# A change to a kernel

A Trainium2 kernel in Tile for eight cores. Each change is traced through the code before it is run; then its result is given, and at the end why.

## The inputs

From the reference program:

~~~python
kernel_name = 'mk_seq_postln_d1_jaxref_r4_11ae71'
~~~

The reference program's inputs, by name, type and shape, before any split over the cores:

~~~text
L0_attn_x: bfloat16 [4, 2048, 256]
L0_attn_wq: bfloat16 [256, 256]
L0_attn_bq: bfloat16 [256]
L0_attn_wk: bfloat16 [256, 256]
L0_attn_bk: bfloat16 [256]
L0_attn_wv: bfloat16 [256, 256]
L0_attn_bv: bfloat16 [256]
L0_attn_wo: bfloat16 [256, 256]
L0_attn_bo: bfloat16 [256]
L0_ffn_W_r: bfloat16 [256, 256]
L0_ffn_W_k: bfloat16 [256, 256]
L0_ffn_W_v: bfloat16 [256, 256]
L0_ffn_mu_r: bfloat16 [256]
L0_ffn_mu_k: bfloat16 [256]
~~~

## The kernel

This version passes the check below.

~~~python
import numpy as np
import ml_dtypes
import concourse.bass as bass
from concourse import mybir
from concourse.kernels.custom_comms.operand import get_peer_info
from concourse.libnrt import ArmIdentity
BF = mybir.dt.bfloat16
F32 = mybir.dt.float32
ALU = mybir.AluOpType
ACTF = mybir.ActivationFunctionType
SHIFT = 80.0
S_TOP = 4 * (SHIFT + 75.0)
NW = 8
VD = 17
def input_shard_spec():
    return {"L0_attn_x": (("core_a", "core_b"), None, None)}
def _consts():
    inwin = np.zeros((128, 32), np.float32)
    for j in range(32):
        for g in range(32):
            if j // 4 == g // 4:
                inwin[j, g] = inwin[64 + j, g] = 1
    rmask = np.ones((128, 9 * 8), np.float32)
    for w in range(8):
        rmask[:, w * 8 + w] = 0
    p = np.arange(128)
    mE = ((p // 16) % 2 == 0).astype(np.float32)[:, None]
    parts = dict(ident=np.eye(128, dtype=np.float32), mE=mE, mO=1 - mE, inwin=inwin, rmask=rmask)
    off, cols, arrs = {}, 0, []
    for k, v in parts.items():
        off[k] = (cols, v.shape[1])
        cols += v.shape[1]
        arrs.append(v)
    sel = np.zeros((64, 1024), np.float32)
    for w in range(NW):
        for a in range(4):
            sel[w * 4 + a, w * 128 + 32 * a] = 1
        sel[32 + w, w * 128:(w + 1) * 128] = 1
    bf = ml_dtypes.bfloat16
    glob = np.arange(128) % 32 == 0
    mk = np.zeros((128, NW, 192), np.float32)
    mk[:, :, 0:128] = 1 + (glob[:, None] & glob[None, :])[:, None, :]
    for w in range(NW):
        mk[:, w, 128:] = glob[:, None]
        mk[:, w, 128 + 4 * w:132 + 4 * w] = 0
    return np.concatenate(arrs, 1).astype(bf), off, sel.astype(bf), mk.reshape(128, -1).astype(bf)
DUE0, PERIOD = 30.0, 2.6
VERBOSE = False
RZ_MIN = 1e-30
class Sched:
    def __init__(self, psum):
        self.ops, self.by, self.psum, self.due = [], {}, psum, {}
    def op(self, name, engs, fn, deps=(), alloc=None, frees=None, ready=0.0, due=None):
        assert name not in self.by, name
        o = dict(name=name, engs=engs, fn=fn, deps=list(deps), alloc=alloc, frees=frees, ready=ready, due=due)
        self.ops.append(o)
        self.by[name] = o
    def run(self):
        order, pending = [], {o["name"]: o for o in self.ops}
        succ = {o["name"]: [] for o in self.ops}
        for o in self.ops:
            for d in o["deps"]:
                succ[d].append(o["name"])
        lst = {}
        def late(n):
            if n not in lst:
                o = self.by[n]
                t = 1e6 if o["due"] is None else o["due"]
                hop = 0.2 if "PE" in o["engs"] else 0.12
                for s in succ[n]:
                    t = min(t, late(s) - hop)
                lst[n] = t - min(o["engs"].values())
            return lst[n]
        for o in self.ops:
            late(o["name"])
        users = {}
        for o in self.ops:
            if o["frees"]:
                users[o["frees"]] = users.get(o["frees"], 0) + 1
        bufs = {k: [0.0] * n for k, n in self.psum.items()}
        held, done, free_at, t = {}, {}, {}, 0.0
        engines = sorted({e for o in self.ops for e in o["engs"]})
        while pending:
            nxt, started = 1e9, False
            ready = []
            for o in pending.values():
                if any(d not in done for d in o["deps"]):
                    continue
                tr = max([o["ready"]] + [done[d][0] + (0.2 if done[d][1] == "PE" else 0.12) for d in o["deps"]])
                if o["alloc"]:
                    if not bufs[o["alloc"]]:
                        continue
                    tr = max(tr, min(bufs[o["alloc"]]) + 0.1)
                if tr > t + 1e-9:
                    nxt = min(nxt, tr)
                else:
                    ready.append(o)
            ready.sort(key=lambda o: lst[o["name"]])
            for o in ready:
                idle = [e for e in o["engs"] if free_at.get(e, 0.0) <= t + 1e-9]
                if not idle:
                    nxt = min(nxt, min(free_at[e] for e in o["engs"]))
                    continue
                if o["alloc"] and not (bufs[o["alloc"]] and min(bufs[o["alloc"]]) + 0.1 <= t + 1e-9):
                    continue
                e = min(idle, key=lambda e: o["engs"][e])
                quick = min(o["engs"], key=lambda e: max(free_at.get(e, 0.0), t) + o["engs"][e])
                if quick != e:
                    nxt = min(nxt, free_at[quick])
                    continue
                if e == "PE" and o["alloc"]:
                    o["gap"] = t - max(free_at.get(e, 0.0), min(bufs[o["alloc"]]) + 0.1)
                end = t + o["engs"][e]
                free_at[e] = end
                done[o["name"]] = (end, e)
                order.append((t, e, o))
                del pending[o["name"]]
                started = True
                if o["alloc"]:
                    b = min(bufs[o["alloc"]])
                    bufs[o["alloc"]].remove(b)
                    held[o["name"]] = [o["alloc"], users[o["name"]], 0.0]
                if o["frees"]:
                    f = held[o["frees"]]
                    f[1] -= 1
                    f[2] = max(f[2], end)
                    if f[1] == 0:
                        bufs[f[0]].append(f[2])
            if not started:
                assert nxt < 1e9, list(pending)[:5]
                t = nxt
        self.done = done
        self.span = max(v[0] for v in done.values())
        return order
def kernel(tc, ins, outs):
    nc = tc.nc
    out = outs[0]
    x = ins["L0_attn_x"].rearrange("b s c -> (b s) c")
    cpack, coff, sel_np, mk_np = _consts()
    cdram = nc.inline_tensor(cpack)
    seldram = nc.inline_tensor(sel_np)
    mkdram = nc.inline_tensor(mk_np)
    hsel_np = np.zeros((8, 8, 2), np.float32)
    for c in range(8):
        if c % 2 == 1:
            hsel_np[c, c - 1, :] = 1
    hsel_dram = nc.inline_tensor(hsel_np.astype(ml_dtypes.bfloat16).reshape(64, 2))
    with (
        tc.sbuf_pool(name="cst", bufs=1) as cst,
        tc.sbuf_pool(name="wk", bufs=3) as wk,
        tc.psum_pool(name="ps_s", bufs=1) as ps_s,
        tc.psum_pool(name="ps_m", bufs=4) as ps_m,
    ):
        T = {"warm": 0}
        def mtile(shape, name, dt=F32):
            full = ps_m.tile([128, 512], dt, name=name, tag="m")
            for _ in range(T["warm"]):
                nc.tensor.matmul(full[:, 0:256], lhsT=ones[:, 0:128], rhs=ones[:], start=True, stop=True,
                                 skip_group_check=True)
            T["warm"] = 0
            n = int(np.prod(shape[1:]))
            v = full[0:shape[0], 0:n]
            if len(shape) == 3:
                v = v.rearrange("p (a b) -> p a b", a=shape[1])
            elif len(shape) == 4:
                v = v.rearrange("p (a b c) -> p a b c", a=shape[1], b=shape[2])
            return v
        C = cst.tile([128, cpack.shape[1]], BF, name="C")
        nc.scalar.dma_start(out=C[:], in_=cdram[:, :])
        def cc_(k):
            o, n = coff[k]
            return C[:, o:o + n]
        ident = cc_("ident")
        wnat = {k: cst.tile([128, 2, 256], BF, name="n_" + k) for k in ["wq", "wk", "wv", "wo", "W_r", "W_k", "W_v"]}
        def wload(eng, k):
            src = ins["L0_attn_" + k] if k[0] == "w" else ins["L0_ffn_" + k]
            eng.dma_start(out=wnat[k][:], in_=src.rearrange("(h p) c -> p h c", p=128))
        wload(nc.scalar, "wq")
        wload(nc.scalar, "wk")
        nshift = cst.tile([128, 1], F32, name="nshift")
        nc.vector.memset(nshift[:], -SHIFT)
        stop_ = cst.tile([128, 1], F32, name="stop")
        nc.vector.memset(stop_[:], S_TOP)
        ntop = cst.tile([128, 1], F32, name="ntop")
        nc.vector.memset(ntop[:], 0.25 * S_TOP - SHIFT)
        nhalf = cst.tile([128, 1], F32, name="nhalf")
        nc.vector.memset(nhalf[:], -0.5)
        scr = cst.tile([128, 1], F32, name="scr")
        nc.scalar.activation(scr[:], nshift[:], ACTF.Exp)
        ones = cst.tile([128, 256], BF, name="ones")
        nc.vector.memset(ones[:], 1.0)
        BR = cst.tile([128, 2, 256], BF, name="BR")
        nc.gpsimd.memset(BR[:], 0.0)
        nc.gpsimd.dma_start(out=BR[0:1, 1, :], in_=ins["L0_attn_bk"][None, :])
        nc.gpsimd.dma_start(out=BR[0:1, 0, :], in_=ins["L0_attn_bq"][None, :])
        BR2 = cst.tile([128, 4, 256], BF, name="BR2")
        nc.vector.memset(BR2[:], 0.0)
        for i, k in enumerate(["L0_ffn_mu_r", "L0_ffn_mu_k", "L0_attn_bv", "L0_attn_bo"]):
            nc.gpsimd.dma_start(out=BR2[0:1, i, :], in_=ins[k][None, :])
        pid = nc.sync.partition_id()
        own = (pid % 2) * 1024
        oth = 1024 - (pid % 2) * 1024
        xo = cst.tile([128, NW, 256], BF, name="xo")
        xt_ = cst.tile([128, NW, 256], BF, name="xt_")
        xg = cst.tile([64, 256], BF, name="xg")
        hsel = cst.tile([8, 2], BF, name="hsel")
        SEL = cst.tile([128, 1024], BF, name="SEL")
        def xload(w0, n):
            nc.sync.dma_start(
                out=xo[:, w0:w0 + n, :],
                in_=x[bass.ds(own + 128 * w0, 128 * n), :].rearrange("(w p) c -> p w c", p=128))
        xload(6, 2)
        xload(4, 2)
        wload(nc.sync, "wv")
        nc.sync.dma_start(out=xg[0:32, :], in_=x[bass.ds(own, 1024), :].rearrange("(g s) c -> g s c", s=32)[:, 0, :])
        nc.sync.dma_start(out=xg[32:64, :], in_=x[bass.ds(oth, 1024), :].rearrange("(g s) c -> g s c", s=32)[:, 0, :])
        xload(0, 4)
        nc.sync.dma_start(out=xt_[:], in_=x[bass.ds(oth, 1024), :].rearrange("(w p) c -> p w c", p=128))
        nc.sync.dma_start(out=SEL[0:64, :], in_=seldram[:, :])
        wload(nc.sync, "wo")
        wload(nc.sync, "W_k")
        wload(nc.sync, "W_r")
        wload(nc.sync, "W_v")
        nc.sync.dma_start(out=hsel[:], in_=hsel_dram[bass.ds(pid * 8, 8), :])
        mEf = cst.tile([128, 2], F32, name="mEf")
        o0 = coff["mE"][0]
        nc.vector.tensor_copy(mEf[:], C[:, o0:o0 + 2])
        v17 = cst.tile([128, NW, 16, VD], BF, name="v17")
        nc.vector.memset(v17[:, :, :, 16:17], 1.0)
        vg = cst.tile([128, 16, VD], BF, name="vg")
        nc.gpsimd.memset(vg[:, :, 16:17], 1.0)
        FIX = cst.tile([128, 16, VD], BF, name="FIX")
        nc.vector.memset(FIX[:], 0.0)
        e0 = float(np.exp(-SHIFT))
        nc.vector.memset(FIX[32:40, :, 16:17], 1920.0 * e0)
        nc.gpsimd.memset(SEL[64:128, :], 0.0)
        BP = cst.tile([128, 256], BF, name="BP")
        nc.vector.memset(BP[:], 0.0)
        def copy(eng, dst, src):
            if eng == "ACT":
                nc.scalar.copy(dst, src)
            else:
                nc.vector.tensor_copy(dst, src)
        def scaled(eng, dst, src, col):
            if eng == "ACT":
                nc.scalar.activation(dst, src, ACTF.Copy, scale=col)
            else:
                nc.vector.tensor_scalar(dst, src, col, None, ALU.mult)
        S = Sched({"m": 4, "s": 1})
        op = S.op
        EV512 = {"ACT": 0.478, "DVE": 0.598}
        EVP512 = {"ACT": 0.571, "DVE": 0.658}
        EV256 = {"ACT": 0.264, "DVE": 0.331}
        EVP256 = {"ACT": 0.357, "DVE": 0.391}
        def ev(name, src, dst, dur=EV512, deps=()):
            op(name, dur, lambda e: copy(e, dst, T[src][:]), [src, *deps], frees=src)
        WT = {k: cst.tile([128, 2, 256], BF, name="T_" + k)
              for k in ("wq", "wk", "wv", "wo", "W_k", "W_r", "W_kA", "W_kB", "W_rA", "W_rB", "W_v")}
        def wtrans(k, ready):
            def f(e):
                if k == "wq":
                    T["warm"] = 9
                pt = T["t_" + k] = mtile([128, 2, 256], "wt")
                for kc in range(2):
                    for oh in range(2):
                        nc.tensor.matmul(pt[:, kc, oh * 128:(oh + 1) * 128],
                                         lhsT=wnat[k][:, oh, kc * 128:(kc + 1) * 128], rhs=ident,
                                         start=True, stop=True)
            op("t_" + k, {"PE": 0.27 if k != "wq" else 0.43}, f, alloc="m", ready=ready)
        for k, rdy in (("wq", 2.7), ("wk", 3.2), ("wv", 5.0), ("wo", 8.5)):
            wtrans(k, rdy)
            ev("T_" + k, "t_" + k, WT[k][:])
        def mu_cols(e):
            pvc = T["muc"] = mtile([128, 8], "pvc")
            for i in range(3):
                for hf in range(2):
                    nc.tensor.matmul(pvc[:, 2 * i + hf:2 * i + hf + 1], lhsT=BR2[:, i, hf * 128:(hf + 1) * 128],
                                     rhs=ident[:, 0:1], start=True, stop=True)
        muc = cst.tile([128, 2, 2, 2], F32, name="muc")
        bvc = cst.tile([128, 2], BF, name="bvc")
        def mu_ev(e):
            pvc = T["muc"]
            nc.vector.tensor_copy(muc[:, 0].rearrange("p a b -> p (a b)"), pvc[:, 0:4])
            nc.vector.tensor_scalar(muc[:, 1].rearrange("p a b -> p (a b)"), pvc[:, 0:4], -1.0, 1.0,
                                    ALU.mult, ALU.add)
            nc.vector.tensor_copy(bvc[:], pvc[:, 4:6])
        op("muc", {"PE": 0.3}, mu_cols, alloc="m", ready=8.0)
        op("muE", {"DVE": 0.3}, mu_ev, ["muc"], frees="muc")
        def bias_out(e):
            pbp = T["pbp"] = mtile([1, 256], "pbp")
            for kc in range(2):
                nc.tensor.matmul(pbp[:], lhsT=bvc[:, kc:kc + 1], rhs=WT["wo"][:, kc, :], start=(kc == 0), stop=False)
            nc.tensor.matmul(pbp[:], lhsT=ident[:, 0:1], rhs=BR2[:, 3, :], start=False, stop=True)
        op("pbp", {"PE": 0.45}, bias_out, ["muE", "T_wo"], alloc="m")
        ev("BP", "pbp", BP[0:1, :], EV256)
        for k, mi, rdy in (("W_k", 1, 9.0), ("W_r", 0, 9.5)):
            wtrans(k, rdy)
            ev("T_" + k, "t_" + k, WT[k][:])
            for ab, n in ((0, "A"), (1, "B")):
                for kc in range(2):
                    op(f"T_{k}{n}{kc}", {"DVE": 0.2, "Pool": 0.89},
                       lambda e, k=k, n=n, kc=kc, ab=ab, mi=mi: (nc.gpsimd if e == "Pool" else nc.vector).tensor_scalar(
                           WT[k + n][:, kc, :], WT[k][:, kc, :], muc[:, ab, mi, kc:kc + 1], None, ALU.mult),
                       ["T_" + k, "muE"])
        wtrans("W_v", 10.0)
        op("T_W_v", EV512, lambda e: (
            nc.scalar.activation(WT["W_v"][:], T["t_W_v"][:], ACTF.Copy, scale=0.5) if e == "ACT" else
            nc.vector.tensor_scalar(WT["W_v"][:], T["t_W_v"][:], 0.5, None, ALU.mult)), ["t_W_v"], frees="t_W_v")
        KD = [f"T_W_k{n}{kc}" for n in "AB" for kc in range(2)]
        RD = [f"T_W_r{n}{kc}" for n in "AB" for kc in range(2)]
        xT = cst.tile([128, 2, 1024], BF, name="xT")
        qT = cst.tile([128, 2, 1024], BF, name="qT")
        kM = [cst.tile([128, 2, 1024], BF, name="kE"), cst.tile([128, 2, 1024], BF, name="kO")]
        kF = cst.tile([128, 2, 768], BF, name="kF")
        def proj(key, wname, bi, rhs_of, n):
            p = T[key] = mtile([128, 2, n], "pp")
            for t in range(2):
                nc.tensor.matmul(p[:, t, :], lhsT=BR[:, bi, t * 128:(t + 1) * 128], rhs=ones[:, 0:n],
                                 start=True, stop=False)
                for kc in range(2):
                    nc.tensor.matmul(p[:, t, :], lhsT=WT[wname][:, kc, t * 128:(t + 1) * 128], rhs=rhs_of(kc),
                                     start=False, stop=(kc == 1))
        for pc, rdy in ((3, 3.6), (2, 4.1), (1, 6.0), (0, 6.0)):
            tk = slice(pc * 256, pc * 256 + 256)
            def xtr(e, pc=pc):
                pt = T[f"x{pc}"] = mtile([128, 2, 256], "xt")
                for i in range(2):
                    for kc in range(2):
                        nc.tensor.matmul(pt[:, kc, i * 128:(i + 1) * 128],
                                         lhsT=xo[:, 2 * pc + i, kc * 128:(kc + 1) * 128], rhs=ident,
                                         start=True, stop=True)
            op(f"x{pc}", {"PE": 0.3}, xtr, alloc="m", ready=rdy)
            ev(f"X{pc}", f"x{pc}", xT[:, :, tk])
            op(f"q{pc}", {"PE": 0.68}, lambda e, pc=pc, tk=tk: proj(f"q{pc}", "wq", 0, lambda kc: xT[:, kc, tk], 256),
               [f"X{pc}", "T_wq"], alloc="m", ready=4.5)
            ev(f"Q{pc}", f"q{pc}", qT[:, :, tk])
            op(f"k{pc}", {"PE": 0.7}, lambda e, pc=pc, tk=tk: proj(f"k{pc}", "wk", 1, lambda kc: xT[:, kc, tk], 256),
               [f"X{pc}", "T_wk"], alloc="m", ready=4.5)
            if pc != 3:
                ev(f"KF{pc}", f"k{pc}", kF[:, :, tk])
            for i in range(2):
                if pc == 3:
                    op(f"K{pc}{i}", EVP512, lambda e, pc=pc, tk=tk, i=i: scaled(
                        e, kM[i][:, :, tk], T[f"k{pc}"][:], mEf[:, i:i + 1]), [f"k{pc}"], frees=f"k{pc}")
                else:
                    op(f"K{pc}{i}", {"DVE": 0.26, "Pool": 1.53}, lambda e, pc=pc, tk=tk, i=i: (
                        nc.gpsimd if e == "Pool" else nc.vector).tensor_scalar(
                            kM[i][:, :, tk], kF[:, :, tk], mEf[:, i:i + 1], None, ALU.mult), [f"KF{pc}"])
            def pv(e, pc=pc):
                p = T[f"v{pc}"] = mtile([128, 2, 16, 16], "pv")
                for i in range(2):
                    w = pc * 2 + i
                    for kc in range(2):
                        nc.tensor.matmul(p[:, i], lhsT=xT[:, kc, w * 128:(w + 1) * 128], rhs=WT["wv"][:, kc, :],
                                         start=(kc == 0), stop=(kc == 1))
            op(f"v{pc}", {"PE": 0.46}, pv, [f"X{pc}", "T_wv"], alloc="m")
            ev(f"V{pc}", f"v{pc}", v17[:, 2 * pc:2 * pc + 2, :, 0:16])
        xgT = cst.tile([128, 2, 2, 64], BF, name="xgT")
        kgM = [cst.tile([128, 2, 64], BF, name="kgE"), cst.tile([128, 2, 64], BF, name="kgO")]
        qg = cst.tile([128, 2, 32], BF, name="qg")
        TB = cst.tile([128, 2, 2, 4, 32], F32, name="TB")
        EB = cst.tile([128, 2, 2, 4, 32], F32, name="EB")
        DG = cst.tile([128, 2, 4, 32], BF, name="DG")
        xrT = cst.tile([128, 2, 8], BF, name="xrT")
        def g_x(e):
            pg = T["gx"] = mtile([128, 4, 64], "pg")
            for kc in range(2):
                for d in range(2):
                    nc.tensor.matmul(pg[:, 2 * kc + d, :], lhsT=xg[:, kc * 128:(kc + 1) * 128],
                                     rhs=ident[0:64, 0:64], start=True, stop=True)
        SM = {"ACT": 0.25, "DVE": 0.2}
        op("gx", {"PE": 0.25}, g_x, alloc="m", ready=5.3)
        op("GX", EV256, lambda e: copy(e, xgT[:].rearrange("p a b c -> p (a b) c"), T["gx"][:]), ["gx"], frees="gx")
        op("gk", {"PE": 0.25}, lambda e: proj("gk", "wk", 1, lambda kc: xgT[:, kc, 0, :], 64), ["GX", "T_wk"], alloc="m")
        for i in range(2):
            op(f"GK{i}", {"ACT": 0.3, "DVE": 0.26}, lambda e, i=i: scaled(e, kgM[i][:], T["gk"][:], mEf[:, i:i + 1]),
               ["gk"], frees="gk")
        op("gq", {"PE": 0.2}, lambda e: proj("gq", "wq", 0, lambda kc: xgT[:, kc, 0, 0:32], 32), ["GX", "T_wq"],
           alloc="m")
        ev("GQ", "gq", qg[:], {"ACT": 0.12, "DVE": 0.13})
        def g_v(e):
            p = T["gv"] = mtile([128, 16, 16], "pgv")
            for kc in range(2):
                nc.tensor.matmul(p[:], lhsT=xgT[:, kc].rearrange("p a b -> p (a b)"), rhs=WT["wv"][:, kc, :],
                                 start=(kc == 0), stop=(kc == 1))
        op("gv", {"PE": 0.25}, g_v, ["GX", "T_wv"], alloc="m")
        ev("GV", "gv", vg[:, :, 0:16], EV256)
        oi = coff["inwin"][0]
        inw = C[:, oi:oi + 32].unsqueeze(1).unsqueeze(1).to_broadcast([128, 2, 4, 32])
        def g_s(e):
            sg = T["gs"] = ps_s.tile([128, 4, 4, 128], F32, name="sg", tag="s")
            for c in range(2):
                for t in range(2):
                    for e2 in range(2):
                        for jj in range(2):
                            j = 2 * c + jj
                            nc.tensor.matmul(
                                sg[64 * c:64 * c + 64, jj, 2 * t + e2, 0:32],
                                lhsT=kgM[e2][32 * j:32 * j + 32, t, :],
                                rhs=qg[32 * j:32 * j + 32, t, :], start=True, stop=True)
        def g_tb(e):
            sgv = T["gs"][:, 0:2, :, 0:32]
            nc.vector.tensor_tensor(TB[:, 1], sgv, inw, ALU.mult)
            nc.vector.tensor_tensor(TB[:, 0], sgv, TB[:, 1], ALU.add)
            nc.vector.tensor_scalar(TB[:], TB[:], S_TOP, None, ALU.min)
        op("gs", {"PE": 0.25}, g_s, ["GQ", "GK0", "GK1"], alloc="s")
        op("gt", {"DVE": 1.1}, g_tb, ["gs"], frees="gs")
        op("ge", {"ACT": 0.55}, lambda e: nc.scalar.activation(EB[:], TB[:], ACTF.Exp, bias=nshift[:], scale=0.25),
           ["gt"])
        op("gd", {"DVE": 0.35, "Pool": 0.65}, lambda e: (nc.gpsimd if e == "Pool" else nc.vector).tensor_tensor(
            DG[:].rearrange("p a b c -> p (a b c)"), EB[:, 0].rearrange("p a b c -> p (a b c)"),
            EB[:, 1].rearrange("p a b c -> p (a b c)"), ALU.subtract), ["ge"])
        def g_o(e):
            OG = T["go"] = ps_s.tile([128, 4, 512], F32, name="OG", tag="s")
            for t in range(2):
                for e2 in range(2):
                    for jj in range(2):
                        for c in range(2):
                            h = 8 * t + 2 * (2 * c + jj) + e2
                            k = (2 * t + jj) * 2 + e2
                            nc.tensor.matmul(OG[0:32, c, k * VD:(k + 1) * VD], lhsT=DG[64 * c:64 * c + 64, jj, 2 * t + e2, :],
                                             rhs=vg[64 * c:64 * c + 64, h, :], start=True, stop=True)
        op("go", {"PE": 0.28}, g_o, ["gd", "GV"], alloc="s")
        op("GO", {"ACT": 0.3, "DVE": 0.37}, lambda e: [copy(
            e, FIX[0:32].rearrange("p (t c a) d -> p c t a d", t=2, c=2)[:, c],
            T["go"][0:32, c, 0:8 * VD].rearrange("p (t a d) -> p t a d", t=2, a=4)) for c in range(2)],
           ["go"], frees="go")
        def r_x(e):
            pr = T["rx"] = mtile([128, 2, 8], "pr")
            ro = coff["rmask"][0]
            for kc in range(2):
                for i in range(16):
                    src = xo if i < 8 else xt_
                    ri = ro + 8 * min(i, 8)
                    nc.tensor.matmul(pr[:, kc, :], lhsT=src[:, i % 8, kc * 128:(kc + 1) * 128], rhs=C[:, ri:ri + 8],
                                     start=(i == 0), stop=(i == 15))
        op("rx", {"PE": 0.9}, r_x, alloc="m", ready=8.0)
        ev("RX", "rx", xrT[:], SM)
        def r_v(e):
            p = T["rv"] = mtile([128, 16, 16], "pr3")
            for kc in range(2):
                nc.tensor.matmul(p[32:40], lhsT=xrT[:, kc, :], rhs=WT["wv"][:, kc, :], start=(kc == 0), stop=(kc == 1))
        op("rv", {"PE": 0.4}, r_v, ["RX", "T_wv"], alloc="m")
        op("RV", EV256, lambda e: (
            nc.scalar.activation(FIX[32:40, :, 0:16], T["rv"][32:40], ACTF.Copy, scale=e0) if e == "ACT" else
            nc.vector.tensor_scalar(FIX[32:40, :, 0:16], T["rv"][32:40], e0, None, ALU.mult)), ["rv"], frees="rv")
        RZ = cst.tile([128, NW, 16], F32, name="RZ")
        hT = cst.tile([128, 2, 1025], BF, name="hT")
        hs = [cst.tile([128, 256], BF, name=f"h{w}") for w in range(NW)]
        mine = cst.tile([128, NW, 256], BF, name="mine")
        every = cst.tile([128, 7, NW, 256], BF, name="every")
        hall = cst.tile([8, 256], BF, name="hall")
        def wtile(key, shape, dt, bufs=3):
            T[key] = wk.tile(shape, dt, name=key.rstrip("0123456789_"), bufs=bufs)
            return T[key]
        def layernorm(tag, w, src_op, src, dst, deps, frees=None, due=None, normdur=0.452):
            def stats(e):
                nc.vector.bn_stats(wtile(f"st{tag}{w}", [128, 6], F32)[:], src())
            def aggr(e):
                nc.vector.bn_aggr(wtile(f"mv{tag}{w}", [128, 2], F32)[:], T[f"st{tag}{w}"][:])
            def rstd(e):
                rs = wtile(f"rs{tag}{w}", [128, 1], F32)
                nc.gpsimd.tensor_scalar(rs[:], T[f"mv{tag}{w}"][:, 1:2], 1e-5, 1.0, ALU.add, ALU.mult)
                nc.gpsimd.tensor_tensor(rs[:], rs[:], nhalf[:], ALU.pow)
            def norm(e):
                (nc.gpsimd if e == "Pool" else nc.vector).tensor_scalar(
                    dst, src(), T[f"mv{tag}{w}"][:, 0:1], T[f"rs{tag}{w}"][:], ALU.subtract, ALU.mult)
            op(f"st{tag}{w}", {"DVE": 0.331}, stats, [src_op, *deps])
            op(f"mv{tag}{w}", {"DVE": 0.075}, aggr, [f"st{tag}{w}"])
            op(f"rs{tag}{w}", {"Pool": 0.77}, rstd, [f"mv{tag}{w}"])
            op(f"nm{tag}{w}", {"DVE": normdur} if tag == "a" else {"DVE": normdur, "Pool": 0.95}, norm, [f"rs{tag}{w}"], frees=frees, due=due)
        pa_of = {}
        for k in range(128):
            a = ArmIdentity(k, n=128)
            pa_of[a.logical] = a.pa
        def send(w, cc):
            for arm in tc.SwitchCoreId([mybir.EngineType.Pool], n=128):
                base, rank = arm.logical - arm.logical % 8, arm.logical % 8
                root = pa_of[base]
                if rank:
                    to = get_peer_info(arm.pa, root)
                    cc.remote_dma(every[:, rank - 1, w, :], mine[:, w, :], remote_sem=cc.sems[w], pid=to.peer_pid,
                                  routing_id=to.peer_routing_id, dma_engine_mask=to.peer_dma_mask)
                else:
                    n = sum(get_peer_info(pa_of[base + r], root).peer_dma_mask.bit_count() for r in range(1, 8))
                    cc.wait_inc(cc.sems[w], n, acquire=[every[:, :, w, :]])
        def window(w, cc):
            pc = w // 2
            tok = slice(w * 128, w * 128 + 128)
            def sA(e):
                s = T[f"s{w}"] = ps_s.tile([128, 4, 4, 128], F32, name="s", tag="s")
                for t in range(2):
                    for e2 in range(2):
                        for j in range(4):
                            nc.tensor.matmul(s[:, j, 2 * t + e2, :], lhsT=kM[e2][32 * j:32 * j + 32, t, tok],
                                             rhs=qT[32 * j:32 * j + 32, t, tok], start=True, stop=True)
            op(f"s{w}", {"PE": 0.4}, sA, [f"Q{pc}", f"K{pc}0", f"K{pc}1"], alloc="s")
            for c in range(2):
                def sC(e, c=c):
                    m = wtile(f"sc{w}_{c}", [128, 2, 4, 128], F32)
                    src = T[f"s{w}"][:, 2 * c:2 * c + 2]
                    T[f"cut{w}_{c}"] = e
                    if e == "ACT":
                        nc.scalar.activation(m[:], src, ACTF.Relu, bias=stop_[:], scale=-1.0)
                    else:
                        nc.vector.tensor_scalar(m[:], src, S_TOP, None, ALU.min)
                def sX(e, c=c):
                    P = wtile(f"P{w}_{c}", [128, 2, 4, 128], BF, 6)
                    if T[f"cut{w}_{c}"] == "ACT":
                        nc.scalar.activation(P[:], T[f"sc{w}_{c}"][:], ACTF.Exp, bias=ntop[:], scale=-0.25)
                    else:
                        nc.scalar.activation(P[:], T[f"sc{w}_{c}"][:], ACTF.Exp, bias=nshift[:], scale=0.25)
                op(f"c{w}_{c}", {"DVE": 1.14, "ACT": 1.1}, sC, [f"s{w}"], frees=f"s{w}")
                op(f"e{w}_{c}", {"ACT": 0.98}, sX, [f"c{w}_{c}"])
                def sP(e, c=c):
                    if c == 0:
                        T[f"o{w}"] = mtile([128, 16, VD], "o")
                    o, P = T[f"o{w}"], T[f"P{w}_{c}"]
                    for jj in range(2):
                        for t in range(2):
                            for e2 in range(2):
                                h = 8 * t + 2 * (2 * c + jj) + e2
                                nc.tensor.matmul(o[:, h, :], lhsT=P[:, jj, 2 * t + e2, :], rhs=v17[:, w, h, :],
                                                 start=(c == 0 and jj == 0 and t == 0 and e2 == 0), stop=False,
                                                 skip_group_check=True)
                if c == 0:
                    op(f"o{w}", {"PE": 0.2}, sP, [f"e{w}_0", f"e{w}_1", f"V{pc}"], alloc="m")
                else:
                    op(f"o{w}b", {"PE": 0.2}, sP, [f"e{w}_1", f"o{w}"])
            op(f"of{w}", {"PE": 0.15}, lambda e: nc.tensor.matmul(
                T[f"o{w}"][:], lhsT=SEL[:, tok], rhs=FIX[:], start=False, stop=True, skip_group_check=True),
               [f"o{w}b", "GO", "RV"])
            op(f"rz{w}", {"DVE": 0.165}, lambda e: nc.vector.reciprocal(RZ[:, w, :], T[f"o{w}"][:, :, 16]), [f"of{w}"])
            op(f"on{w}", {"DVE": 0.335}, lambda e: nc.vector.tensor_tensor(
                wtile(f"on{w}", [128, 16, 16], BF)[:], T[f"o{w}"][:, :, 0:16],
                RZ[:, w, :].unsqueeze(2).to_broadcast([128, 16, 16]), ALU.mult), [f"rz{w}"], frees=f"o{w}")
            def sT(e):
                onf = T[f"on{w}"][:].rearrange("p h d -> p (h d)")
                pt = T[f"a{w}"] = mtile([128, 2, 128], "onT")
                for kc in range(2):
                    nc.tensor.matmul(pt[:, kc, :], lhsT=onf[:, kc * 128:(kc + 1) * 128], rhs=ident, start=True,
                                     stop=True)
            op(f"a{w}", {"PE": 0.15}, sT, [f"on{w}"], alloc="m")
            op(f"A{w}", EV256, lambda e: copy(e, wtile(f"onT{w}", [128, 2, 128], BF)[:], T[f"a{w}"][:]), [f"a{w}"],
               frees=f"a{w}")
            def sY(e):
                y = T[f"y{w}"] = mtile([128, 256], "y")
                nc.tensor.matmul(y[:], lhsT=ident, rhs=xo[:, w, :], start=True, stop=False)
                nc.tensor.matmul(y[:], lhsT=ones[:, 0:128], rhs=BP[:], start=False, stop=False)
                for t in range(2):
                    nc.tensor.matmul(y[:], lhsT=T[f"onT{w}"][:, t, :], rhs=WT["wo"][:, t, :], start=False,
                                     stop=(t == 1))
            op(f"y{w}", {"PE": 0.52}, sY, [f"A{w}", "T_wo", "BP"], alloc="m")
            layernorm("a", w, f"y{w}", lambda: T[f"y{w}"][:], hs[w][:], [], frees=f"y{w}")
            def sH(e):
                ph = T[f"p{w}"] = mtile([128, 2, 128], "ph")
                for kc in range(2):
                    nc.tensor.matmul(ph[:, kc, :], lhsT=hs[w][:, kc * 128:(kc + 1) * 128], rhs=ident, start=True,
                                     stop=True)
            op(f"p{w}", {"PE": 0.15}, sH, [f"nma{w}"], alloc="m")
            ev(f"H{w}", f"p{w}", hT[:, :, 1 + w * 128:129 + w * 128], EV256)
            if w == 7:
                op("halo", {"Pool": 0.3}, lambda e: cc.remote_dma_broadcast_einops(
                    hall[:], hs[7][127:128, :], remote_sem=cc.sems[8], repeat="R p c -> S (R p) c"), ["nma7"])
            prev = f"H{w - 1}" if w else "HH"
            cur = slice(1 + w * 128, 129 + w * 128)
            prv = slice(w * 128, 128 + w * 128)
            def sK(e):
                pk = T[f"g{w}"] = mtile([128, 2, 128], "pk")
                for m in range(2):
                    n = 0
                    for sl, wt in ((cur, "W_kA"), (prv, "W_kB")):
                        for kc in range(2):
                            nc.tensor.matmul(pk[:, m, :], lhsT=WT[wt][:, kc, m * 128:(m + 1) * 128],
                                             rhs=hT[:, kc, sl], start=(n == 0), stop=(n == 3))
                            n += 1
            def sR(e):
                r = T[f"r{w}"] = mtile([128, 256], "r")
                n = 0
                for sl, wt in ((cur, "W_rA"), (prv, "W_rB")):
                    for kc in range(2):
                        nc.tensor.matmul(r[:], lhsT=hT[:, kc, sl], rhs=WT[wt][:, kc, :], start=(n == 0), stop=(n == 3))
                        n += 1
            op(f"g{w}", {"PE": 0.53}, sK, [f"H{w}", prev, *KD], alloc="m")
            def sRelu(e):
                kr = wtile(f"kr{w}", [128, 2, 128], BF)
                if e == "ACT":
                    nc.scalar.activation(kr[:], T[f"g{w}"][:], ACTF.Relu)
                else:
                    nc.vector.tensor_scalar(kr[:], T[f"g{w}"][:], 0.0, None, ALU.max)
            op(f"G{w}", EV256, sRelu, [f"g{w}"], frees=f"g{w}")
            op(f"k2{w}", {"Pool": 0.62, "DVE": 0.25}, lambda e: (nc.gpsimd if e == "Pool" else nc.vector).tensor_tensor(
                wtile(f"kk{w}", [128, 2, 128], BF)[:], T[f"kr{w}"][:], T[f"kr{w}"][:], ALU.mult), [f"G{w}"])
            op(f"r{w}", {"PE": 0.53}, sR, [f"H{w}", prev, *RD], alloc="m")
            op(f"th{w}", {"ACT": 0.264}, lambda e: nc.scalar.activation(
                wtile(f"th{w}", [128, 256], BF)[:], T[f"r{w}"][:], ACTF.Tanh, scale=0.5), [f"r{w}"], frees=f"r{w}")
            def sV(e):
                vv = T[f"vv{w}"] = mtile([128, 256], "vv")
                for m in range(2):
                    nc.tensor.matmul(vv[:], lhsT=T[f"kk{w}"][:, m, :], rhs=WT["W_v"][:, m, :], start=(m == 0),
                                     stop=(m == 1))
            op(f"vv{w}", {"PE": 0.25}, sV, [f"k2{w}", "T_W_v"], alloc="m")
            op(f"u{w}", {"DVE": 0.35}, lambda e: nc.vector.scalar_tensor_tensor(
                wtile(f"u{w}", [128, 256], F32)[:], T[f"th{w}"][:], 1.0, T[f"vv{w}"][:], ALU.add, ALU.mult),
               [f"vv{w}", f"th{w}"], frees=f"vv{w}")
            def sZ(e):
                eng = nc.gpsimd if e == "Pool" else nc.vector
                eng.tensor_tensor(wtile(f"z{w}", [128, 256], F32)[:], T[f"u{w}"][:], hs[w][:], ALU.add)
            op(f"z{w}", {"Pool": 0.62, "DVE": 0.33}, sZ, [f"u{w}"])
            layernorm("b", w, f"z{w}", lambda: T[f"z{w}"][:], mine[:, w, :], [], normdur=0.323)
            op(f"sd{w}", {"Pool": 0.3}, lambda e: send(w, cc), [f"nmb{w}"], due=DUE0 + PERIOD * (7 - w))
        ok = cst.tile([128, 128], F32, name="ok")
        bad = cst.tile([128, 1], BF, name="bad")
        okm = cst.tile([128, 1], F32, name="okm")
        flag = cst.tile([1, 16], F32, name="flag")
        fall = cst.tile([1, 8, 16], F32, name="fall")
        fmax = cst.tile([1, 1], F32, name="fmax")
        fint = cst.tile([1, 1], mybir.dt.int32, name="fint")
        def f_ok(e):
            nc.vector.tensor_scalar(ok[:], RZ[:].rearrange("p w h -> p (w h)"), RZ_MIN, None, ALU.is_ge)
            nc.vector.tensor_reduce(okm[:], ok[:], axis=mybir.AxisListType.X, op=ALU.min)
            nc.vector.tensor_scalar(bad[:], okm[:], -1.0, 1.0, ALU.mult, ALU.add)
        def f_cnt(e):
            p = T["fl"] = mtile([1, 16], "fl")
            nc.tensor.matmul(p[:], lhsT=bad[:], rhs=ones[:, 0:16], start=True, stop=True)
        op("flo", {"DVE": 0.5}, f_ok, [])
        op("fl", {"PE": 0.15}, f_cnt, ["flo"], alloc="m")
        op("FL", {"DVE": 0.1, "ACT": 0.15}, lambda e: copy(e, flag[:], T["fl"][:]), ["fl"], frees="fl")
        groups = [list(range(8))]
        with tc.collective(replica_groups=groups, shared_outs=[every[:], hall[:], fall[:]], sems=10) as cc:
            op("flb", {"Pool": 0.3}, lambda e: cc.remote_dma_broadcast_einops(
                fall[:], flag[:], remote_sem=cc.sems[9], repeat="R p c -> S p R c"), ["FL"],
               due=DUE0 + PERIOD * 6)
            def f_in(e):
                cc.wait_inc(cc.sems[9], 16, acquire=[fall[:]])
                nc.vector.tensor_reduce(fmax[:], fall[:].rearrange("p r c -> p (r c)"), axis=mybir.AxisListType.X,
                                        op=ALU.max)
                nc.vector.tensor_copy(fint[:], fmax[:])
            op("fli", {"DVE": 0.3}, f_in, ["flb"], ready=1.0)
            for w in range(7, -1, -1):
                window(w, cc)
            def halo_in(e):
                cc.wait_inc(cc.sems[8], 16, acquire=[hall[:]])
                phl = T["hh"] = mtile([128, 2], "phl")
                for kc in range(2):
                    nc.tensor.matmul(phl[:, kc:kc + 1], lhsT=hall[:, kc * 128:(kc + 1) * 128], rhs=hsel[:, 0:1],
                                     start=True, stop=True)
            op("hh", {"PE": 0.3}, halo_in, ["H1"], alloc="m")
            ev("HH", "hh", hT[:, :, 0], SM)
            S.by["flo"]["deps"] = [f"rz{w}" for w in range(NW)]
            S.by["fli"]["deps"] = ["flb", "stb0"]
            order = S.run()
            if VERBOSE:
                for t, e, o in order:
                    print("%.2f %s %s" % (t, e, o["name"]))
                print("span", S.span)
            with tc.manual_schedule():
                for t, e, o in order:
                    T["warm"] = max(0, int((o.get("gap", 0.0) - 0.2) / 0.11)) if 4.5 < t < 45 else 0
                    o["fn"](e)
                ov = out.rearrange("b s c -> (b s) c").rearrange("(r w p) c -> w p r c", r=8, w=NW)
                for w in range(7, -1, -1):
                    for arm in tc.SwitchCoreId([mybir.EngineType.SP], n=128):
                        if arm.logical % 8 == 0:
                            nc.sync.dma_start(out=ov[w][:, 0, :], in_=mine[:, w, :])
                            nc.sync.dma_start(out=ov[w][:, 1:8, :], in_=every[:, :, w, :])
        every2 = cst.tile([128, 8, NW, 256], BF, name="every2")
        hall2 = cst.tile([8, 256], BF, name="hall2")
        fv = nc.values_load(fint[0:1, 0:1], min_val=0, max_val=128 * 8)
        with tc.If(fv > 0):
            T["warm"] = 0
            def again(*names):
                for n in names:
                    o = S.by[n]
                    o["fn"]("DVE" if "DVE" in o["engs"] else next(iter(o["engs"])))
            mk = cst.tile([128, NW, 192], BF, name="mk")
            nc.sync.dma_start(out=mk[:].rearrange("p w k -> p (w k)"), in_=mkdram[:, :])
            RS = cst.tile([128, 16, VD], BF, name="RS")
            nc.vector.memset(RS[:], 0.0)
            nc.vector.memset(RS[32:40, :, 16:17], 1920.0)
            again("rv")
            nc.vector.tensor_copy(RS[32:40, :, 0:16], T["rv"][32:40])
            for w in range(7, -1, -1):
                tok = slice(w * 128, w * 128 + 128)
                E0 = wk.tile([128, 16], F32, name="E0")
                o = mtile([128, 16, VD], "o")
                for h in range(16):
                    t, j, e2 = h // 8, (h % 8) // 2, h % 2
                    rows = slice(32 * j, 32 * j + 32)
                    s2 = mtile([128, 192], "s2")
                    nc.tensor.matmul(s2[:, 0:128], lhsT=qT[rows, t, tok], rhs=kM[e2][rows, t, tok], start=True,
                                     stop=True)
                    nc.tensor.matmul(s2[:, 128:192], lhsT=qT[rows, t, tok], rhs=kgM[e2][rows, t, :], start=True,
                                     stop=True)
                    sm = wk.tile([128, 192], F32, name="sm")
                    nc.vector.tensor_tensor(sm[:], s2[:], mk[:, w, :], ALU.mult)
                    nm = wk.tile([128, 1], F32, name="nm")
                    nc.vector.tensor_reduce(nm[:], sm[:], axis=mybir.AxisListType.X, op=ALU.max)
                    nc.vector.tensor_scalar(nm[:], nm[:], 0.0, -0.25, ALU.max, ALU.mult)
                    pf = wk.tile([128, 192], F32, name="pf")
                    nc.scalar.activation(pf[:], sm[:], ACTF.Exp, bias=nm[:], scale=0.25)
                    nc.scalar.activation(E0[:, h:h + 1], nm[:], ACTF.Exp)
                    pb = wk.tile([128, 192], BF, name="pb")
                    nc.vector.tensor_copy(pb[:, 0:128], pf[:, 0:128])
                    nc.vector.tensor_scalar(pb[:, 128:192], pf[:, 128:192], E0[:, h:h + 1], None, ALU.subtract)
                    pt = mtile([128, 2, 128], "pt")
                    nc.tensor.matmul(pt[:, 0, :], lhsT=pb[:, 0:128], rhs=ident, start=True, stop=True)
                    nc.tensor.matmul(pt[0:64, 1, :], lhsT=pb[:, 128:192], rhs=ident, start=True, stop=True)
                    pT = wk.tile([128, 2, 128], BF, name="pT")
                    nc.vector.tensor_copy(pT[:, 0, :], pt[:, 0, :])
                    nc.vector.tensor_copy(pT[0:64, 1, :], pt[0:64, 1, :])
                    nc.tensor.matmul(o[:, h, :], lhsT=pT[:, 0, :], rhs=v17[:, w, h, :], start=True, stop=False)
                    nc.tensor.matmul(o[:, h, :], lhsT=pT[0:64, 1, :], rhs=vg[0:64, h, :], start=False, stop=True)
                rb = mtile([128, 16, VD], "rb")
                nc.tensor.matmul(rb[:], lhsT=SEL[:, tok], rhs=RS[:], start=True, stop=True)
                tr = wk.tile([128, 16, VD], F32, name="tr")
                nc.vector.tensor_tensor(tr[:], rb[:], E0[:].unsqueeze(2).to_broadcast([128, 16, VD]), ALU.mult)
                to = wk.tile([128, 16, VD], F32, name="to")
                nc.vector.tensor_tensor(to[:], o[:], tr[:], ALU.add)
                rz = wk.tile([128, 16], F32, name="rzz")
                nc.vector.reciprocal(rz[:], to[:, :, 16])
                nc.vector.tensor_tensor(wtile(f"on{w}", [128, 16, 16], BF)[:], to[:, :, 0:16],
                                        rz[:].unsqueeze(2).to_broadcast([128, 16, 16]), ALU.mult)
                again(f"a{w}", f"A{w}", f"y{w}", f"sta{w}", f"mva{w}", f"rsa{w}", f"nma{w}", f"p{w}", f"H{w}")
            with tc.collective(replica_groups=groups, shared_outs=[every2[:], hall2[:]], sems=2) as c2:
                n2 = c2.remote_dma_broadcast_einops(hall2[:], hs[7][127:128, :], remote_sem=c2.sems[0],
                                                    repeat="R p c -> S (R p) c")
                c2.wait_inc(c2.sems[0], n2, acquire=[hall2[:]])
                ph2 = mtile([128, 2], "phl")
                for kc in range(2):
                    nc.tensor.matmul(ph2[:, kc:kc + 1], lhsT=hall2[:, kc * 128:(kc + 1) * 128], rhs=hsel[:, 0:1],
                                     start=True, stop=True)
                nc.vector.tensor_copy(hT[:, :, 0], ph2[:])
                for w in range(7, -1, -1):
                    again(f"g{w}", f"G{w}", f"k2{w}", f"r{w}", f"th{w}", f"vv{w}", f"u{w}", f"z{w}", f"stb{w}",
                          f"mvb{w}", f"rsb{w}", f"nmb{w}")
                n2 = c2.remote_dma_broadcast_einops(every2[:], mine[:], remote_sem=c2.sems[1],
                                                    repeat="R p w c -> S p R w c")
                c2.wait_inc(c2.sems[1], n2, acquire=[every2[:]])
            for w in range(8):
                nc.sync.dma_start(out=ov[w], in_=every2[:, :, w, :])
~~~

## The check

Each version is built for the chip and then run in the instruction-level simulator with its race detector on. The run must end, and the outputs must be finite and agree with the reference within bounds. A version can fail by a data race, a semaphore race, a deadlock, NaN or inf, wrong values, a read of memory that it has not written, or a refusal by the build. The simulator fills memory that was never written with NaN and refuses most reads of bytes that still belong to an earlier tile. Tile gives a tile its slot at its first write; tiles of one tag take their slots in the order in which the code first writes them, while other ready work may be reordered; a deadlock over slots is found when the kernel is built. The race detector takes semaphore waits and drains, with what follows from them, as order. Queue order serves between TensorE's matmuls and transposes, except in the row-tile case below; on another engine it does not order a compute instruction's write after an earlier compute instruction's read, whatever the distance. It also counts as data races, when nothing orders them, two engines on one PSUM bank and 32-partition quadrant, reads included; two matmuls from different row tiles of one tiling mode into one bank and quadrant; and two Pool instructions in which different Q7 cores both read or both write the same 16 partitions, the cores being counted from each operand's start partition. A wait on an engine's compute instruction covers its earlier compute instructions. Most reads of SBUF or PSUM bytes last written under another tensor's name are refused, padding included.

## Change 1, to the kernel above

~~~diff
--- before.py
+++ after.py
@@ -462,13 +462,23 @@
                 rs = wtile(f"rs{tag}{w}", [128, 1], F32)
                 nc.gpsimd.tensor_scalar(rs[:], T[f"mv{tag}{w}"][:, 1:2], 1e-5, 1.0, ALU.add, ALU.mult)
                 nc.gpsimd.tensor_tensor(rs[:], rs[:], nhalf[:], ALU.pow)
+            def nbias(e):
+                nc.gpsimd.tensor_scalar(wtile(f"nb{tag}{w}", [128, 1], F32)[:], T[f"mv{tag}{w}"][:, 0:1],
+                                        T[f"rs{tag}{w}"][:], -1.0, ALU.mult, ALU.mult)
             def norm(e):
+                if e == "ACT":
+                    nc.scalar.activation(dst, src(), ACTF.Identity, bias=T[f"nb{tag}{w}"][:], scale=T[f"rs{tag}{w}"][:])
+                    return
                 (nc.gpsimd if e == "Pool" else nc.vector).tensor_scalar(
                     dst, src(), T[f"mv{tag}{w}"][:, 0:1], T[f"rs{tag}{w}"][:], ALU.subtract, ALU.mult)
             op(f"st{tag}{w}", {"DVE": 0.331}, stats, [src_op, *deps])
             op(f"mv{tag}{w}", {"DVE": 0.075}, aggr, [f"st{tag}{w}"])
             op(f"rs{tag}{w}", {"Pool": 0.77}, rstd, [f"mv{tag}{w}"])
-            op(f"nm{tag}{w}", {"DVE": normdur} if tag == "a" else {"DVE": normdur, "Pool": 0.95}, norm, [f"rs{tag}{w}"], frees=frees, due=due)
+            if tag == "a":
+                op(f"nb{tag}{w}", {"Pool": 0.35}, nbias, [f"rs{tag}{w}"])
+                op(f"nm{tag}{w}", {"ACT": 0.36}, norm, [f"nb{tag}{w}"], frees=frees, due=due)
+            else:
+                op(f"nm{tag}{w}", {"DVE": normdur, "Pool": 0.95}, norm, [f"rs{tag}{w}"], frees=frees, due=due)
         pa_of = {}
         for k in range(128):
             a = ArmIdentity(k, n=128)
~~~

### Trace

1. The hunk, in order:
   - `nbias` is new. On Pool it writes `wtile(f"nb{tag}{w}", [128, 1], F32)` from `mv` column 0 and `rs`, giving -mean*rs.
   - `norm` gains an ACT branch: Identity with bias `T[f"nb{tag}{w}"]` and scale `T[f"rs{tag}{w}"]`.
   - For tag "a", op `nba{w}` is added (Pool), and `nma{w}` moves to `{"ACT": 0.36}` with dep `nba{w}`. Tag "b" keeps its old op.
   - The new pool tag in `wk` is "nba". No semaphore or PSUM shape changes.

2. Arithmetic. `nbias` forms (mean * rs) * -1, and Identity gives y*rs - mean*rs. That equals (y - mean)*rs, so only the rounding differs, and only slightly.

3. Are the operands legal? `nbias` reads and writes SBUF only, so Pool is allowed. Its pointer scalar is F32 [128,1] and the other scalar is an immediate. ACT reads PSUM `y{w}` and writes SBUF `hs[w][:]`. Bias and scale as per-partition SBUF pointers are what the Trainium skill's ScalarE pages allow, and identity is a cheap function. That holds.

4. Does Pool race with itself across cores? `rs`, `mv` and `nb` all span partitions 0-127 from start 0, so core k touches 16k..16k+15 in each. The neighbouring Pool instruction before it is the `pow` on `rs[:]`, with the same mapping. Tile supplies the semaphores. Nothing is open here.

5. PSUM lifetime. `y{w}` has one `frees` user, `nma{w}`, so `users` stays 1. `stats` (DVE) reads y, then aggr, rstd and nbias follow, then ACT reads. That chain of deps separates the DVE and ACT reads of the bank. `hs[w]` is then read by `p{w}`, whose dep is `nma{w}`. Closed.

6. Slots in the main schedule. `wtile` names a tile `key.rstrip("0123456789_")`, so `nba7` and all the others become "nba", with bufs=3. Windows run 7 down to 0. In window order nba7, nba6 and nba5 take the three slots, nba4 needs one of them back, and in all 8 tiles pass through. `late` may shift the order, but there are still 8 tiles for 3 slots. Space is 3 small columns in `wk`, which is negligible.

7. Who else calls `norm`? The fallback under `tc.If(fv > 0)` replays ops. Its list is `again(f"a{w}", f"A{w}", f"y{w}", f"sta{w}", f"mva{w}", f"rsa{w}", f"nma{w}", f"p{w}", f"H{w}")`. `nba{w}` is absent. Does something else write it there? `again` runs only the named `fn`; it does not follow deps. So `nbias` is never called in the branch.

8. Which engine does the replayed `nma` get? `"DVE" if "DVE" in o["engs"] else next(iter(o["engs"]))` with engs `{"ACT": 0.36}` gives "ACT". The branch therefore reads `T["nba7"]`, the tile object left by the main schedule. `rs` and `y` are fresh, because `rstd` and `sY` call `wtile`/`mtile` again.

9. Do other replayed functions lean on old rotating tiles? `A` rewrites onT, `sta` rewrites st, and `mva` rewrites mv. `g`, `G`, `k2`, `r`, `th`, `vv`, `u`, `z`, `stb`, `mvb` and `rsb` each remake their tile before its reader. `on{w}` is made explicitly. Only "nba" is stale.

10. Consequence. The Python body of the `If` is traced at build whether or not `fv` is positive at run time. So old nba7 has an accessor in the fallback, and its release must wait for that accessor. Main-path trips with three slots: the first three nba tiles are all still to be read in the branch, and so are the rest. The fourth tile's first write, inside `nbias`, needs a release. That release depends on an ACT instruction in the `If`, which comes after the main schedule. The main schedule holds that fourth `nbias` and everything up to `values_load`. Neither can go first: a cycle over slots.

11. Could it show as a stale read instead? That would need the slot to be handed over before its last accessor was traced. Releases depend on all accessors, so the wait comes first. Wrong values from old statistics would also need the branch to run.

12. Weighing: the main-path arithmetic, operands and PSUM order hold. The missing `nba{w}` in the replay keeps eight "nba" tiles live across three slots, on every schedule. The forecast is a slot deadlock found at build. A stale-tile read is the less likely alternative.

Verdict before the run: it deadlocks (chance of passing: 5 in 100).

### Result

The version deadlocked.

~~~text
concourse.bass_interp.DeadlockException: Deadlock detected!
Tile nba_872 (needed by I-873, InstTensorScalarPtr from kernel.py::466) is waiting for a slot of tag 'nba' (without tag= or offset=, a tile's tag is its name) of pool 'wk' (bufs=3); all of that tag's slots are held by nba_730, nba_732, nba_788.
Tile r_908 (needed by I-909, InstMatmult from kernel.py::592) is waiting for a slot of tag 'm' of pool 'ps_m' (bufs=4); all of that tag's slots are held by onT_904, pk_891, pp_878, y_830.
If the tiles on a line above must be live at the same time, raise bufs= for their tag or give some of them another tag.
Core 0, ins I-888, InstActivation from kernel.py::470 deadlocked waiting for instruction I-873, InstTensorScalarPtr from kernel.py::466 to complete in instruction I-888
Core 0, ins I-902, InstTensorCopy from kernel.py::241 deadlocked waiting for instruction I-888, InstActivation from kernel.py::470 to start in instruction I-902
Core 0, ins I-910, InstMatmult from kernel.py::592 deadlocked waiting for instruction I-909, InstMatmult from kernel.py::592 to start in instruction I-910
Core 0, ins I-911, InstMatmult from kernel.py::592 deadlocked waiting for instruction I-910, InstMatmult from kernel.py::592 to start in instruction I-911
Core 0, ins I-914, InstActivation from kernel.py::598 deadlocked waiting for instruction I-902, InstTensorCopy from kernel.py::241 to start in instruction I-914
Core 0, ins I-918, InstTensorCopy from kernel.py::241 deadlocked waiting for instruction I-914, InstActivation from kernel.py::598 to start in instruction I-918
Core 0, ins I-920, InstTensorScalarPtr from kernel.py::463 deadlocked waiting for instruction I-873, InstTensorScalarPtr from kernel.py::466 to start in instruction I-920
Core 0, ins I-921, InstTensorTensor from kernel.py::464 deadlocked waiting for instruction I-920, InstTensorScalarPtr from kernel.py::463 to complete in instruction I-921
[cut]
~~~

## Trying a fix

Steps 7 to 10 found this fault: the `again` list in the `If` omits `nba{w}`, so the replayed `nma{w}` reads the main schedule's tiles. The message agrees: nba_872 waits for a slot of tag 'nba' (bufs=3) held by nba_730, nba_732 and nba_788; the waits on I-873 and I-888 follow.

~~~diff
--- before.py
+++ after.py
@@ -732,5 +732,5 @@
                 nc.vector.tensor_tensor(wtile(f"on{w}", [128, 16, 16], BF)[:], to[:, :, 0:16],
                                         rz[:].unsqueeze(2).to_broadcast([128, 16, 16]), ALU.mult)
-                again(f"a{w}", f"A{w}", f"y{w}", f"sta{w}", f"mva{w}", f"rsa{w}", f"nma{w}", f"p{w}", f"H{w}")
+                again(f"a{w}", f"A{w}", f"y{w}", f"sta{w}", f"mva{w}", f"rsa{w}", f"nba{w}", f"nma{w}", f"p{w}", f"H{w}")
             with tc.collective(replica_groups=groups, shared_outs=[every2[:], hall2[:]], sems=2) as c2:
                 n2 = c2.remote_dma_broadcast_einops(hall2[:], hs[7][127:128, :], remote_sem=c2.sems[0],
~~~

With `nba{w}` replayed between `rsa{w}` and `nma{w}`, each branch pass writes a fresh nba tile from fresh statistics, and the main tiles end with their own `nma{w}`. Each nba tile then has one writer and one reader in window order, so three slots serve. The tag 'm' wait in the message hangs on the blocked ACT work and should go with it. What remains is a changed list order of other tags under the new durations. Chance of passing: 88 in 100.

The patched version passed the check.

The pass confirms that the build finds slots for the nba tiles, and that the 'm' wait in the message went with them. The patch cures the fault, adds no order beyond the new data dependence, and keeps the whole change. No printed line shows whether the check took the `If`, so the replayed bias values are argued from code; the patched version was not run on a chip. The code shows no second place to mend.

## Why change 1 failed

The rule that decides the case is Tile's: a slot is handed on only after all traced accessors of its tile are done, and the body of `tc.If(fv > 0)` is traced whatever `fv` is. The run shows its effect. Before the change, the replayed `norm` read only `mv`, `rs` and `src()`, all rewritten by the replay, so no main-schedule tile of these tags was held into the branch.

On a chip. The build stops while the instructions are being ordered, so no program exists and nothing reaches a chip.

The trace in hindsight. The forecast was right, and steps 7 to 10 decided it. Step 4's "The neighbouring Pool instruction before it is the `pow`" was a guess, as `S.run()` may place other Pool work between them. Step 6's window order was likewise not computed. The result settles step 11's doubt: no slot was handed over early. In the patched version the replay computes the bias anew, so the stale operand of steps 8 and 9 is gone as well.

To carry over. When an op that a later branch replays by name gains a new input tile, check that the replay also reruns the producer. If it does not, count the old tiles kept live to the branch against the tag's `bufs`, and note that extra slots would leave a stale value in place wherever the replay recomputes what the tile was made from.
